# A change to a kernel

A Trainium2 kernel in raw Bass. Each change is traced through the code before it is run; then its result is given, and at the end why.

## The inputs

From the reference program:

~~~python
kernel_name = 'mk_vit_tower_d1_tok_img768_r4_a41bc5'
~~~

The reference program's inputs, by name, type and shape:

~~~text
x: float32 [16, 3, 96, 96]
L0_tok_conv_w: float32 [192, 3, 16, 16]
L0_tok_conv_b: float32 [192]
L0_tok_pos_table: float32 [1024, 192]
L0_attn_w_in: float32 [576, 192]
L0_attn_w_out: float32 [192, 192]
L0_ffn_Wg: float32 [128, 192]
L0_ffn_e_bias: float32 [128]
L0_ffn_W_gate_up: float32 [128, 192, 928]
L0_ffn_W_down: float32 [128, 464, 192]
L0_ffn_Wsg: float32 [192, 928]
L0_ffn_Wsu: float32 [192, 928]
L0_ffn_Wsd: float32 [928, 192]
~~~

## The kernel

This version passes the check below. Parts that the changes do not touch are left out, as marked.

~~~python
from contextlib import ExitStack
import numpy as np
import concourse.bass as bass
from concourse import mybir
F32 = mybir.dt.float32
BF16 = mybir.dt.bfloat16
I32 = mybir.dt.int32
U32 = mybir.dt.uint32
ALU = mybir.AluOpType
ACT = mybir.ActivationFunctionType
AX = mybir.AxisListType
RMAX = bass.bass_isa.ReduceOp.max
IMAGES, CHANNELS, SIDE, PATCH = 16, 3, 96, 16
GRID = SIDE // PATCH
SEQ = GRID * GRID
TOKENS = IMAGES * SEQ
PIXELS = CHANNELS * PATCH * PATCH
PIX_CHUNKS = PIXELS // 128
D = 192
HALF = D // 2
TABLE_SIDE = 32
BUSY_LOAD, BUSY_NORM, BUSY_BATCH, BUSY_NORM2 = 10, 22, 14, 20
TT = 96
NT = TOKENS // TT
HEADS, HD = 12, 16
HEADS_HALF = HEADS // 2
PAIRS = IMAGES // 2
DVE_PAIRS, POOL_PAIRS = 2, 3
SLOT = 64
ROW = HEADS * SEQ
REP = 3
GROUPS = HEADS // REP
E, TOPK, CAP, INNER = 128, 6, 192, 464
WIDE = 2 * INNER
DOWN_FULL = 3
DOWN_REST = INNER - DOWN_FULL * 128
KEPT_MAX = TOKENS * TOPK
XROWS = KEPT_MAX + TT
XCOLS = D + 2
ITEMS_MAX = E + KEPT_MAX // (TT + 1)
PASSES_MAX = ITEMS_MAX // 2 + 1
STEPS, LAG = 2 * NT, 2
RANKS_STEP, TABLES_STEP = 4, 6
POOL_STEPS = 7
TABLE = ITEMS_MAX + 7
RING = 4
NOWHERE = 65536.0
ROUTE_SCALE = 2.5
MAGIC = 12582912.0
QMAX = 127.0
TINY = 1e-8
EPS = 1e-5
C_IDENT = 0
C_BEFORE = 128
C_ONES = 256
C_POS = 384
C_COUNT = C_POS + TOKENS
C_HEADK = C_COUNT + TABLE
C_HEADV = C_HEADK + HEADS_HALF * SEQ
C_INDEX = C_HEADV + D
C_END = C_INDEX + 3
def constants():
    c = np.zeros((128, C_END), np.float32)
    c[:, C_IDENT:C_IDENT + 128] = np.eye(128)
    c[:, C_BEFORE:C_BEFORE + 128] = np.triu(np.ones((128, 128)), 1)
    c[:, C_ONES:C_ONES + 128] = 1
    for t in range(TOKENS):
        c[t % SEQ, C_POS + t] = 1
    c[SEQ, C_POS:C_POS + TOKENS] = 1
    c[:, C_COUNT:C_COUNT + TABLE] = np.arange(TABLE)
    for p in range(HALF):
        h = p // HD
        c[p, C_HEADK + h * SEQ:C_HEADK + (h + 1) * SEQ] = 1
    for p in range(REP * SEQ):
        for h in range(HEADS):
            if h % REP == p // SEQ:
                c[p, C_HEADV + h * HD:C_HEADV + (h + 1) * HD] = 1
    c[:, C_INDEX] = np.arange(128)
    c[:, C_INDEX + 2] = np.arange(128) + TOKENS
    return c
def table_steps():
    edges = np.arange(1.0 / TABLE_SIDE, 1.0, 1.0 / TABLE_SIDE, dtype=np.float32)
    at = np.arange(0.0, 1.0 - 1e-6, 1.0 / GRID, dtype=np.float32)
    return [int(v) for v in np.searchsorted(edges, at, side="right")]
def vit_tower(nc, patches, conv_w, conv_b, pos_table, w_in, w_out, w_gate, e_bias,
              w_gate_up, w_down, ws_gate, ws_up, ws_down, consts, out):
    steps = table_steps()
    x_rows = nc.dram_tensor("x_rows", [XROWS, XCOLS], F32).ap()
    sums = [nc.dram_tensor(name, [TOKENS + TT, D], F32).ap() for name in ("sums_even", "sums_odd")]
    with ExitStack() as ctx:
        def sem(name):
            return ctx.enter_context(nc.semaphore(name))
        def keep(name, shape, dt=F32):
            return ctx.enter_context(nc.sbuf_tensor(name, shape, dt))
        cst = keep("cst", [128, C_END])
        ident = cst[:, C_IDENT:C_IDENT + 128]
        before = cst[:, C_BEFORE:C_BEFORE + 128]
        ones = cst[:, C_ONES:C_ONES + 128]
        count = cst[:, C_COUNT:C_COUNT + TABLE]
        ident_b = keep("ident_b", [128, 128], BF16)
# ... lines 101 to 104 left out
        bias = keep("bias", [TT, E])
# ... lines 106 to 111 left out
        am = keep("am", [128, 12])
        gm = keep("gm", [128, 12])
        sc = keep("sc", [128, 40])
        magic = keep("magic", [128, 1])
        minus_magic = keep("minus_magic", [128, 1])
        spare = keep("spare", [1, 1])
        idle = keep("idle", [128, 512], BF16)
        ps = ctx.enter_context(nc.psum_tensor("ps", [128, 8, 512], F32))
        def bank_b(i, n):
            return ps[:, i, 0:n // 2].bitcast(BF16)
        with ExitStack() as part:
            def attn(name, shape, dt=F32):
                return part.enter_context(nc.sbuf_tensor(name, shape, dt))
# ... lines 125 to 130 left out
            wi_q = attn("wi_q", [HALF, 2, 3 * D])
            wo = attn("wo", [HALF, 2, D])
            wo_q = attn("wo_q", [HALF, 2, D], BF16)
            qk = attn("qk", [HALF, 4, TOKENS])
            q_q = attn("q_q", [HALF, 2, IMAGES, SLOT], BF16)
            k_q = attn("k_q", [HALF, 2, TOKENS], BF16)
            k_blk = attn("k_blk", [HALF, 2, IMAGES, HEADS_HALF * SEQ], BF16)
            v = attn("v", [REP * SEQ, IMAGES, D])
            v_blk = attn("v_blk", [REP * SEQ, IMAGES, D], BF16)
            s = attn("s", [128, PAIRS, ROW])
            row = attn("row", [128, 4, PAIRS * HEADS])
            a_q = attn("a_q", [128, PAIRS, ROW], BF16)
            aT = attn("aT", [REP * SEQ, PAIRS, GROUPS, 2, SLOT], BF16)
            headk_b = attn("headk_b", [HALF, HEADS_HALF * SEQ], BF16)
            c_t = attn("c_t", [128, PAIRS, D])
            c_q = attn("c_q", [128, PAIRS, D], BF16)
            cT = attn("cT", [HALF, 2, TOKENS], BF16)
            zq = qk[:, 0:2, :].rearrange("p a (b c) -> p (a b) c", c=D)
            y_t = qk[:, 2:4, :].rearrange("p a (b c) -> p (a b) c", c=D)
            z_rep = k_blk[:].rearrange("p c b k -> p (c b k)").bitcast(F32).rearrange("p (c b k) -> p c b k", c=2, b=IMAGES)
            r = v[0:TT, 0:NT, :]
            cen = v[0:TT, NT:2 * NT, :]
            sq = s[0:TT, 0:3, 0:2 * D].rearrange("p a (b c) -> p a b c", b=2)
            bn = s[0:TT, 4, 0:2 * D].rearrange("p (a c) -> p a c", a=2)
            bn2 = s[0:TT, 5, 0:2 * D].rearrange("p (a c) -> p a c", a=2)
        def moe(name, shape, dt=F32):
            return ctx.enter_context(nc.sbuf_tensor(name, shape, dt))
# ... lines 158 to 203 left out
        def col(i, p=128):
            return sc[0:p, i:i + 1]
        ld_conv, ld_pix, ld_const, ld_pos = sem("ld_conv"), [sem(f"ld_pix{i}") for i in range(NT)], sem("ld_const"), sem("ld_pos")
# ... lines 207 to 209 left out
        consts_b = sem("consts_b")
        conv_done, h_ready = sem("conv_done"), sem("h_ready")
        var_ready, std_ready = sem("var_ready"), sem("std_ready")
        zrep_ready = sem("zrep_ready")
        z_ready, zT_done, zT_ready = sem("z_ready"), sem("zT_done"), sem("zT_ready")
        amax, gmax = sem("amax"), sem("gmax")
        scaled = sem("scaled")
        wi_shift, wi_ready, wo_shift, wo_ready = sem("wi_shift"), sem("wi_ready"), sem("wo_shift"), sem("wo_ready")
        proj_done, proj_copied, proj_max = sem("proj_done"), sem("proj_copied"), sem("proj_max")
        qkv_shift, v_rounded, kblk_ready, vblk_ready, q_ready = sem("v_rounded"), sem("qkv_shift"), sem("kblk_ready"), sem("vblk_ready"), sem("q_ready")
        k_ready = sem("k_ready")
        s_done, s_copied, s_max = sem("s_done"), sem("s_copied"), sem("s_max")
        s_shift, s_diff, e_done, a_ready = sem("s_shift"), sem("s_diff"), sem("e_done"), sem("a_ready")
# ... lines 223 to 238 left out
        def both(name):
            return [sem(name + "_even"), sem(name + "_odd")]
# ... lines 241 to 246 left out
        last_loaded, last_added = both("last_loaded"), sem("last_added")
        dve_chain = sem("dve_chain")
        stored = sem("stored")
        def repeat_tokens(engine_copy, kc):
            return engine_copy(z_rep[:, kc, :, :].rearrange("p b (a k) -> p b a k", a=REP),
                               zT[:, kc, :].rearrange("p (b k) -> p b k", b=IMAGES).unsqueeze(2).to_broadcast([HALF, IMAGES, REP, SEQ]))
        def product_ready(n):
            return (sh_in_ready[0], n + 1) if n < POOL_STEPS else (sh_in_ready[1], n - POOL_STEPS + 1)
        block = ctx.enter_context(nc.Block())
# ... lines 256 to 303 left out
        def _(pool):
# ... lines 305 to 310 left out
            n = [0]
            def all_max(first, width=1):
                n[0] += 1
                pool.wait_ge(amax, n[0])
                pool.partition_all_reduce(gm[:, first:first + width], am[:, first:first + width], 128, RMAX).then_inc(gmax, 1)
            all_max(0)
            all_max(1)
            all_max(2)
            all_max(3, 3)
            all_max(6)
            pool.wait_ge(ld_const, 32)
            pool.wait_ge(v_rounded, 1)
            pool.tensor_tensor(v_blk[:], v[:], cst[0:REP * SEQ, C_HEADV:C_HEADV + D].unsqueeze(1).to_broadcast([REP * SEQ, IMAGES, D]),
                               ALU.mult).then_inc(vblk_ready, 1)
            all_max(7)
            for p in range(PAIRS - POOL_PAIRS, PAIRS):
                pool.wait_ge(factor_ready, 1)
                src = s[:, p, :].rearrange("p (h k) -> p h k", h=HEADS)
                pool.tensor_tensor(src, src, row[:, 2, p * HEADS:(p + 1) * HEADS].unsqueeze(2).to_broadcast([128, HEADS, SEQ]), ALU.mult).then_inc(a_by_pool, 1)
            all_max(8)
            all_max(9)
# ... lines 332 to 338 left out
            def shared_product(n):
                pool.wait_ge(sh_silu, n + 1)
                pool.wait_ge(sh_u_ready, n + 1)
                if n >= LAG:
                    pool.wait_ge(sh_T_done, n - LAG + 1)
                pool.tensor_tensor(sh_i[:, n % LAG, :], sh_g[:, n % LAG, :], sh_u[:, n % LAG, :], ALU.mult).then_inc(sh_in_ready[0], 1)
# ... lines 345 to 370 left out
        def _(act):
# ... lines 372 to 389 left out
            for i in range(3):
                act.wait_ge(conv_done, i + 1)
                act.activation(h[:, 2 * i:2 * i + 2, :], ps[0:TT, i, 0:2 * D].rearrange("p (a c) -> p a c", a=2), ACT.Copy).then_inc(h_ready, 1)
            act.wait_ge(var_ready, 1)
            act.activation(nrm[:, 1, :], nrm[:, 0, :], ACT.Sqrt).then_inc(std_ready, 1)
            for g in range(4):
                half, kc = g // 2, g % 2
                act.wait_ge(zT_done, g + 1)
                act.activation(zT[:, kc, half * 288:(half + 1) * 288], ps[0:HALF, 3 + g, 0:288], ACT.Copy).then_inc(zT_ready, 1)
            act.wait_ge(zT_ready, 4)
            repeat_tokens(act.copy, 0).then_inc(zrep_ready, 1)
            for g in range(8):
                m, half = g // 2, g % 2
                act.wait_ge(proj_done, g + 1)
                act.activation(qk[:, m, half * 288:(half + 1) * 288], ps[0:HALF, g, 0:288], ACT.Copy).then_inc(proj_copied, 1)
            for g in range(8):
                act.wait_ge(proj_done, 8 + g + 1)
                act.activation(v[:, 2 * g:2 * g + 2, :], ps[0:REP * SEQ, g, 0:2 * D].rearrange("p (a c) -> p a c", a=2), ACT.Copy).then_inc(proj_copied, 1)
            act.wait_ge(scaled, 4)
            for c in range(2):
                for first, inverse in ((2, K_I), (0, Q_I)):
                    act.activation(qk[:, first + c, :], qk[:, first + c, :], ACT.Identity, bias=magic[0:HALF, :], scale=col(inverse, HALF)).then_inc(qkv_shift, 1)
            act.activation(v[:, :, :], v[:, :, :], ACT.Identity, bias=magic[0:REP * SEQ, :], scale=col(V_I, REP * SEQ)).then_inc(qkv_shift, 1)
            for p in range(PAIRS):
                act.wait_ge(s_done, p + 1)
                act.activation(s[:, p, :], ps[:, p, 0:ROW], ACT.Copy).then_inc(s_copied, 1)
            act.wait_ge(qkv_shift, 5)
            act.activation(v[:, :, :], v[:, :, :], ACT.Identity, bias=minus_magic[0:REP * SEQ, :]).then_inc(v_rounded, 1)
            act.activation(spare[:], zrow[0:1, 0:1], ACT.Exp)
            act.wait_ge(scaled, 5)
            first = DVE_PAIRS * HEADS
            act.activation(row[:, 0, first:], row[:, 0, first:], ACT.Identity, bias=magic[:, :], scale=col(S_I)).then_inc(s_shift, 1)
            for p in range(DVE_PAIRS, PAIRS):
                act.activation(s[:, p, :], s[:, p, :], ACT.Identity, bias=magic[:, :], scale=col(S_I)).then_inc(s_shift, 1)
            for p in range(PAIRS):
                act.wait_ge(s_diff, p + 1)
                act.activation(s[:, p, :], s[:, p, :], ACT.Exp, scale=col(S_S)).then_inc(e_done, 1)
            for p in range(PAIRS):
                act.wait_ge(aT_done, p + 1)
                act.activation(aT[:, p, :, :, 0:SEQ],
                               bank_b(p % 4, 512)[0:REP * SEQ, :].rearrange("p (g i q) -> p g i q", g=GROUPS, i=2)[:, :, :, 0:SEQ],
                               ACT.Copy).then_inc(aT_ready, 1)
            act.wait_ge(scaled, 3)
            act.activation(zq, z[:, :, :], ACT.Identity, bias=magic[0:TT, :], scale=col(Z_I, TT)).then_inc(z_shift, 1)
            act.wait_ge(scaled, 7)
            for p in range(0, PAIRS, 2):
# ... lines 436 to 507 left out
        def _(pe):
            def keep_busy(times):
                for _ in range(times):
                    pe.matmul(ps[:, 7, :], idle[:, 0:128], idle[:, :], start=True, stop=True)
# ... lines 512 to 525 left out
            def turned(src, first_bank, ready, done):
                for g in range(4):
                    half, kc = g // 2, g % 2
                    pe.wait_ge(ready, 3 * half + 3)
                    for j in range(3):
                        mm = pe.transpose(ps[0:HALF, first_bank + g, j * TT:(j + 1) * TT],
                                          src[:, 3 * half + j, kc * HALF:(kc + 1) * HALF], ident[0:TT, 0:TT])
                    mm.then_inc(done, 1)
            pe.wait_ge(ld_const, 32)
            keep_busy(BUSY_NORM)
            turned(z, 3, z_ready, zT_done)
            pe.wait_ge(wi_ready, 1)
            pe.wait_ge(zT_ready, 4)
            for g in range(8):
                m, half = g // 2, g % 2
                for kc in range(2):
                    mm = pe.matmul(ps[0:HALF, g, 0:288], wi_q[:, kc, m * HALF:(m + 1) * HALF],
                                   zT[:, kc, half * 288:(half + 1) * 288], start=(kc == 0), stop=(kc == 1))
                mm.then_inc(proj_done, 1)
            pe.wait_ge(zrep_ready, 2)
            for g in range(8):
                pe.wait_ge(proj_copied, g + 1)
                for b in range(2):
                    img = 2 * g + b
                    for kc in range(2):
                        keys = z_rep[:, kc, img, :]
                        mm = pe.matmul(ps[0:REP * SEQ, g, b * D:(b + 1) * D], keys,
                                       wi_q[:, kc, 2 * D:3 * D], start=(kc == 0), stop=(kc == 1))
                mm.then_inc(proj_done, 1)
            pe.wait_ge(proj_copied, 16)
            for c in range(2):
                pe.wait_ge(q_ready, c + 1)
                pe.wait_ge(kblk_ready, c + 1)
                for p in range(PAIRS):
                    for b in range(2):
                        mm = pe.matmul(ps[b * SLOT:(b + 1) * SLOT, p, c * 216:(c + 1) * 216],
                                       q_q[:, c, 2 * p + b, :], k_blk[:, c, 2 * p + b, :], start=True, stop=True)
                    if c == 1:
                        mm.then_inc(s_done, 1)
            pe.wait_ge(vblk_ready, 1)
            pe.wait_ge(s_copied, PAIRS)
            pe.wait_ge(consts_b, 3)
            for p in range(PAIRS + 1):
                if p < PAIRS:
                    pe.wait_ge(a_ready, p + 1)
# ... lines 571 to 636 left out
            def shared_turn(n):
                pe.wait_ge(*product_ready(n))
                for c in range(DOWN_FULL + 1):
                    rows = 128 if c < DOWN_FULL else DOWN_REST
                    mm = pe.transpose(ps[0:rows, 2, c * TT:(c + 1) * TT], sh_i[:, n % LAG, c * 128:c * 128 + rows], ident[0:TT, 0:TT])
                mm.then_inc(sh_T_done, 1)
            def shared_down(n):
                t, half = n // 2, n % 2
                pe.wait_ge(sh_T_ready, 2 * n + 2)
                if half == 0 and t >= 1:
                    pe.wait_ge(sh_y_ready, t)
                for c in range(DOWN_FULL + 1):
                    rows = 128 if c < DOWN_FULL else DOWN_REST
                    mm = pe.matmul(ps[0:TT, 3, 0:D], sh_iT[0:rows, c, :], sh_d[0:rows, half, c, :],
                                   start=(half == 0 and c == 0), stop=(half == 1 and c == DOWN_FULL))
                mm.then_inc(sh_y_done, 1)
            def ranks():
                for t in range(NT):
                    pe.wait_ge(mask_ready, t + 1)
                    for j in range(t):
                        pe.matmul(ps[0:TT, 6 + t // 4, (t % 4) * E:(t % 4 + 1) * E], ones_b[0:TT, 0:TT], mask[:, j, :], start=(j == 0), stop=False)
                    pe.matmul(ps[0:TT, 6 + t // 4, (t % 4) * E:(t % 4 + 1) * E], before_b[0:TT, 0:TT], mask[:, t, :], start=(t == 0), stop=True)
                pe.wait_ge(sig_ready, 2)
                for t in range(NT):
                    mm = pe.matmul(ps[:, 5, 0:1], mask[:, t, :], ones_b[0:TT, 0:1], start=(t == 0), stop=(t == NT - 1))
                mm.then_inc(rank_done, 1)
            def bases():
                pe.wait_ge(kept_ready, 1)
                pe.matmul(ps[0:TT, 5, 128:256], kept_b[:, :], before_b[:, :], start=True, stop=True)
                pe.matmul(ps[:, 5, 256:260], before_b[:, :], ecol_b[:, :], start=True, stop=True).then_inc(base_done, 1)
            def tables():
                pe.wait_ge(hot_ready, 1)
                for dst, value in ((ps[0:1, 4, 0:TABLE], 0), (ps[0:1, 5, 0:TABLE], 1)):
                    for second in range(2):
                        pe.matmul(dst, ecol[:, 8 + 4 * second + value:9 + 4 * second + value], oh[:, second, :],
                                  start=(second == 0), stop=(second == 1))
                pe.matmul(ps[0:1, 5, 256:256 + TABLE], ecol[:, 10:11], oh[:, 2, :], start=True, stop=True)
                pe.matmul(ps[0:1, 4, 256:256 + TABLE], ecol[:, 11:12], oh[:, 3, :], start=True, stop=True)
                pe.matmul(ps[0:1, 6, 0:2], ones[:, 0:1], ecol[:, 4:6], start=True, stop=True)
                pe.matmul(ps[0:TT, 7, 0:TABLE], lim_col[:, 0, :], oh[:, 0, :], start=True, stop=False)
                pe.matmul(ps[0:TT, 7, 0:TABLE], lim_col[:, 1, :], oh[:, 1, :], start=False, stop=True).then_inc(table_done, 1)
# ... lines 678 to 697 left out
            def turn_x(j, done):
                for kc in range(2):
                    mm = pe.transpose(ps[0:HALF, 4, kc * TT:(kc + 1) * TT], xt[:, j, kc * HALF:(kc + 1) * HALF], ident[0:TT, 0:TT])
                mm.then_inc(done, 1)
# ... lines 702 to 741 left out
        def _(dve):
            chain = [0]
            def link(ins):
                chain[0] += 1
                ins.then_inc(dve_chain, 1)
                dve.wait_ge(dve_chain, chain[0])
            scales = [0]
            def scale(first, unit, size, inverse, n):
                scales[0] += 1
                dve.wait_ge(gmax, n)
                if unit is None:
                    link(dve.tensor_scalar(col(T0), gm[:, first:first + 1], TINY, None, ALU.max))
                else:
                    link(dve.tensor_scalar(col(T0), gm[:, first:first + 1], col(unit), TINY, ALU.mult, ALU.max))
                link(dve.tensor_scalar(col(size), col(T0), 1.0 / QMAX, None, ALU.mult))
                link(dve.reciprocal(col(inverse), col(size)))
                if unit is not None:
                    link(dve.tensor_tensor(col(inverse), col(inverse), col(unit), ALU.mult))
            def root(var, std, t1, t2, n):
                dve.wait_ge(std_ready, n)
                link(dve.reciprocal(t1, std))
                link(dve.scalar_tensor_tensor(t2, t1, -0.5, var, ALU.mult, ALU.mult))
                link(dve.tensor_tensor(t2, t2, t1, ALU.mult))
                link(dve.scalar_tensor_tensor(t2, t2, 1.5, t1, ALU.add, ALU.mult))
# ... lines 766 to 778 left out
            dve.tensor_scalar(wo_q[:], wo[:], MAGIC, None, ALU.subtract).then_inc(wo_ready, 1)
            dve.wait_ge(ld_const, 32)
            dve.tensor_copy(ident_b[:], ident).then_inc(consts_b, 1)
            dve.tensor_copy(before_b[:], before).then_inc(consts_b, 1)
            dve.tensor_copy(ones_b[:], ones).then_inc(consts_b, 1)
            link(dve.tensor_copy(headk_b[:], cst[0:HALF, C_HEADK:C_HEADK + HEADS_HALF * SEQ]))
            def layer_norm(dst, ready, n):
                for t in range(NT):
                    if n == 1:
                        dve.wait_ge(h_ready, t // 2 + 1)
                    ins = dve.bn_stats(stat[:, t, :], h[:, t, :])
                link(ins)
                for t in range(NT):
                    ins = dve.bn_aggr(mv[:, t, :], stat[:, t, :])
                link(ins)
                dve.tensor_scalar(nrm[:, 0, :], mv[:, :, 1], EPS, None, ALU.add).then_inc(var_ready, 1)
                root(nrm[:, 0, :], nrm[:, 1, :], nrm[:, 2, :], nrm[:, 3, :], n)
                for t in range(NT):
                    dve.tensor_scalar(dst[:, t, :], h[:, t, :], mv[:, t, 0:1], nrm[:, 3, t:t + 1], ALU.subtract, ALU.mult).then_inc(ready, 1)
            layer_norm(z, z_ready, 1)
            dve.wait_ge(z_ready, NT)
            dve.tensor_reduce(am[0:TT, 2:3], z[:], AX.XY, ALU.max, apply_absolute_value=True).then_inc(amax, 1)
            scale(2, None, Z_S, Z_I, 3)
            dve.sem_inc(scaled, 1)
            dve.wait_ge(zT_ready, 4)
            repeat_tokens(dve.tensor_copy, 1).then_inc(zrep_ready, 1)
            for g in range(8):
                dve.wait_ge(proj_copied, g + 1)
                dve.tensor_reduce(row[0:HALF, 0, g:g + 1], qk[:, g // 2, (g % 2) * 288:(g % 2 + 1) * 288], AX.X, ALU.max, apply_absolute_value=True).then_inc(proj_max, 1)
            for g in range(8):
                dve.wait_ge(proj_copied, 8 + g + 1)
                dve.tensor_reduce(row[0:REP * SEQ, 0, 8 + g:9 + g], v[:, 2 * g:2 * g + 2, :], AX.XY, ALU.max, apply_absolute_value=True).then_inc(proj_max, 1)
            dve.wait_ge(proj_max, 16)
            dve.tensor_reduce(am[0:HALF, 3:5], row[0:HALF, 0, 0:8].rearrange("p (a b) -> p a b", a=2), AX.X, ALU.max)
            dve.tensor_reduce(am[0:REP * SEQ, 5:6], row[0:REP * SEQ, 0, 8:16], AX.X, ALU.max).then_inc(amax, 1)
            dve.wait_ge(gmax, 4)
            three = [sc[:, i:i + 3] for i in (T0, Q_S, Q_I)]
            link(dve.tensor_scalar(three[0], gm[:, 3:6], col(WI_S), TINY, ALU.mult, ALU.max))
            link(dve.tensor_scalar(three[1], three[0], 1.0 / QMAX, None, ALU.mult))
            dve.scalar_tensor_tensor(col(S_U), col(Q_S), 1.0 / float(np.sqrt(HD)), col(K_S), ALU.mult, ALU.mult)
            link(dve.reciprocal(three[2], three[1]))
            dve.tensor_scalar(three[2], three[2], col(WI_S), None, ALU.mult).then_inc(scaled, 1)
            for c in range(2):
                dve.wait_ge(qkv_shift, 2 * c + 1)
                link(dve.tensor_scalar(k_q[:, c, :], qk[:, 2 + c, :], MAGIC, None, ALU.subtract))
                dve.tensor_tensor(k_blk[:, c, :, :].rearrange("p b (h k) -> p b h k", h=HEADS_HALF),
                                  k_q[:, c, :].rearrange("p (b k) -> p b k", b=IMAGES).unsqueeze(2).to_broadcast([HALF, IMAGES, HEADS_HALF, SEQ]),
                                  headk_b[:].rearrange("p (h k) -> p h k", h=HEADS_HALF).unsqueeze(1).to_broadcast([HALF, IMAGES, HEADS_HALF, SEQ]),
                                  ALU.mult).then_inc(kblk_ready, 1)
                dve.wait_ge(qkv_shift, 2 * c + 2)
                dve.tensor_scalar(q_q[:, c, :, 0:SEQ], qk[:, c, :].rearrange("p (b s) -> p b s", s=SEQ),
                                  MAGIC, None, ALU.subtract).then_inc(q_ready, 1)
            for p in range(PAIRS):
                dve.wait_ge(s_copied, p + 1)
                src = s[:, p, :].rearrange("p (h k) -> p h k", h=HEADS)
                dve.tensor_reduce(row[:, 0, p * HEADS:(p + 1) * HEADS], src, AX.X, ALU.max)
                dve.tensor_reduce(row[:, 1, p * HEADS:(p + 1) * HEADS], src, AX.X, ALU.min).then_inc(s_max, 1)
            dve.wait_ge(s_max, PAIRS)
            dve.tensor_reduce(am[:, 6:7], row[:, 0:2, :], AX.XY, ALU.max, apply_absolute_value=True).then_inc(amax, 1)
            scale(6, S_U, S_S, S_I, 5)
            dve.sem_inc(scaled, 1)
            heads = lambda x, i, p: x[:, i, p * HEADS:(p + 1) * HEADS].unsqueeze(2).to_broadcast([128, HEADS, SEQ])
            first = DVE_PAIRS * HEADS
# ... lines 842 to 851 left out
            link(ins)
            link(dve.reciprocal(row[:, 3, :], row[:, 2, :]))
            dve.tensor_reduce(am[:, 7:8], row[:, 3, :], AX.X, ALU.max).then_inc(amax, 1)
            scale(7, None, A_S, A_I, 6)
            dve.tensor_scalar(row[:, 2, :], row[:, 3, :], col(A_I), None, ALU.mult).then_inc(factor_ready, 1)
            dve.wait_ge(factor_ready, 1)
            for p in range(PAIRS + 1):
# ... lines 859 to 875 left out
                ins = dve.tensor_reduce(row[:, 0, p // 2:p // 2 + 1], ps[:, 4 + p // 2, 0:2 * D], AX.X, ALU.max, apply_absolute_value=True)
            link(ins)
            dve.tensor_reduce(am[:, 8:9], row[:, 0, 0:4], AX.X, ALU.max).then_inc(amax, 1)
            scale(8, C_U, C_S, C_I, 7)
            link(dve.tensor_tensor(col(Y_U), col(C_S), col(WO_S), ALU.mult))
            dve.sem_inc(scaled, 1)
            for p in range(0, PAIRS, 2):
                dve.wait_ge(c_shift, p // 2 + 1)
                dve.tensor_scalar(c_q[:, p:p + 2, :], c_t[:, p:p + 2, :], MAGIC, None, ALU.subtract).then_inc(c_ready, 1)
            dve.wait_ge(z_shift, 1)
            dve.tensor_scalar(zq, zq, MAGIC, col(Z_S, TT), ALU.subtract, ALU.mult).then_inc(zq_ready, 1)
            for i in range(3):
                dve.wait_ge(y_done, i + 1)
                ins = dve.tensor_reduce(row[0:TT, 1, i:i + 1], ps[0:TT, 4 + i, 0:2 * D], AX.X, ALU.max, apply_absolute_value=True)
            link(ins)
            dve.tensor_reduce(am[0:TT, 9:10], row[0:TT, 1, 0:3], AX.X, ALU.max).then_inc(amax, 1)
            scale(9, Y_U, Y_S, Y_I, 8)
            dve.sem_inc(scaled, 1)
            dve.wait_ge(zq_ready, 1)
            for i in range(3):
# ... lines 896 to 902 left out
            for i in range(3):
                two = slice(2 * i, 2 * i + 2)
                dve.tensor_tensor(cen[:, two, :], r[:, two, :], bn[:, 0, :].unsqueeze(1).to_broadcast([TT, 2, D]), ALU.subtract).then_inc(cen_ready, 1)
            dve.wait_ge(sq_done, 1)
            dve.tensor_scalar(bn[:, 0, :], ps[0:TT, 6, 0:D], 1.0 / TOKENS, EPS, ALU.mult, ALU.add).then_inc(var_ready, 1)
            root(bn[:, 0, :], bn[:, 1, :], bn2[:, 0, :], bn2[:, 1, :], 2)
            link(dve.tensor_tensor(cen, cen, bn2[:, 1, :].unsqueeze(1).to_broadcast([TT, NT, D]), ALU.mult))
            dve.tensor_reduce(am[0:TT, 10:11], cen, AX.XY, ALU.max, apply_absolute_value=True).then_inc(amax, 1)
            scale(10, None, R_S, R_I, 9)
            dve.sem_inc(scaled, 1)
            link(dve.tensor_scalar(cen, cen, col(R_I, TT), MAGIC, ALU.mult, ALU.add))
            link(dve.tensor_scalar(y_t, cen, MAGIC, col(R_S, TT), ALU.subtract, ALU.mult))
            link(dve.tensor_tensor(h[:], h[:], y_t, ALU.add))
            layer_norm(z2, z2_ready, 3)
            def shared_product(n):
                dve.wait_ge(sh_silu, n + 1)
                dve.wait_ge(sh_gu_done, 2 * n + 2)
                dve.wait_ge(sh_T_done, n - LAG + 1)
                dve.tensor_tensor(sh_i[:, n % LAG, :], sh_g[:, n % LAG, :], ps[0:TT, 1, 0:INNER], ALU.mult).then_inc(sh_in_ready[1], 1)
# ... lines 922 to 943 left out
            def chosen(slot, values):
                return dve.tensor_tensor(pick[:, slot, :, :], eq[:, t, :, :],
                                         values[:, t, :].unsqueeze(1).to_broadcast([TT, TOPK, E]), ALU.mult)
# ... lines 947 to 1062 left out
_NAMES = ["patches", "conv_w", "conv_b", "pos_table", "w_in", "w_out", "w_gate", "e_bias",
          "w_gate_up", "w_down", "ws_gate", "ws_up", "ws_down", "consts"]
def kernel(x, L0_tok_conv_w, L0_tok_conv_b, L0_tok_pos_table, L0_attn_w_in, L0_attn_w_out, L0_ffn_Wg,
# ... lines 1066 to 1068 left out
    def halves(w):
        return np.ascontiguousarray(np.asarray(w).T.reshape(2, HALF, -1).transpose(1, 0, 2))
# ... lines 1071 to 1082 left out
    for name, a in zip(_NAMES, values):
        arrays[f"in_{name}"] = np.ascontiguousarray(a)
        args.append(nc.dram_tensor(f"in_{name}", a.shape, mybir.dt.from_np(a.dtype), kind="ExternalInput").ap())
    out = nc.dram_tensor("out_h", (IMAGES, SEQ, D), F32, kind="ExternalOutput").ap()
# ... lines 1087 to 1090 left out
~~~

## The check

Each version is built for the chip and then run in the instruction-level simulator with its race detector on. The run must end, and the outputs must be finite and agree with the reference within bounds. A version can fail by a data race, a semaphore race, a deadlock, NaN or inf, wrong values, a read of memory that it has not written, or a refusal by the build. The simulator fills memory that was never written with NaN and refuses most reads of bytes that still belong to an earlier tile. The race detector takes semaphore waits and drains, with what follows from them, as order. Queue order serves between TensorE's matmuls and transposes, except in the row-tile case below; on another engine it does not order a compute instruction's write after an earlier compute instruction's read, whatever the distance. It also counts as data races, when nothing orders them, two engines on one PSUM bank and 32-partition quadrant, reads included; two matmuls from different row tiles of one tiling mode into one bank and quadrant; and two Pool instructions in which different Q7 cores both read or both write the same 16 partitions, the cores being counted from each operand's start partition. A wait on an engine's compute instruction covers its earlier compute instructions. Most reads of SBUF or PSUM bytes last written under another tensor's name are refused, padding included.

## Change 1, to the kernel above

~~~diff
--- before.py
+++ after.py
@@ -57,7 +57,7 @@
 C_COUNT = C_POS + TOKENS
 C_HEADK = C_COUNT + TABLE
 C_HEADV = C_HEADK + HEADS_HALF * SEQ
-C_INDEX = C_HEADV + D
+C_INDEX = C_HEADV + REP * SEQ
 C_END = C_INDEX + 3
 def constants():
     c = np.zeros((128, C_END), np.float32)
@@ -71,10 +71,7 @@
     for p in range(HALF):
         h = p // HD
         c[p, C_HEADK + h * SEQ:C_HEADK + (h + 1) * SEQ] = 1
-    for p in range(REP * SEQ):
-        for h in range(HEADS):
-            if h % REP == p // SEQ:
-                c[p, C_HEADV + h * HD:C_HEADV + (h + 1) * HD] = 1
+        c[p, C_HEADV + h % REP * SEQ:C_HEADV + (h % REP + 1) * SEQ] = 1
     c[:, C_INDEX] = np.arange(128)
     c[:, C_INDEX + 2] = np.arange(128) + TOKENS
     return c
@@ -131,25 +128,28 @@
             wi_q = attn("wi_q", [HALF, 2, 3 * D])
             wo = attn("wo", [HALF, 2, D])
             wo_q = attn("wo_q", [HALF, 2, D], BF16)
-            qk = attn("qk", [HALF, 4, TOKENS])
+            qkv = attn("qkv", [HALF, 6, TOKENS])
+            qk = qkv[:, 0:4, :]
+            v_q = attn("v_q", [HALF, 2, TOKENS], BF16)
+            v_rep = attn("v_rep", [HALF, 2, IMAGES, REP * SEQ], BF16)
             q_q = attn("q_q", [HALF, 2, IMAGES, SLOT], BF16)
             k_q = attn("k_q", [HALF, 2, TOKENS], BF16)
             k_blk = attn("k_blk", [HALF, 2, IMAGES, HEADS_HALF * SEQ], BF16)
-            v = attn("v", [REP * SEQ, IMAGES, D])
+            sums_in = attn("sums_in", [TT, 2, NT, D])
             v_blk = attn("v_blk", [REP * SEQ, IMAGES, D], BF16)
             s = attn("s", [128, PAIRS, ROW])
             row = attn("row", [128, 4, PAIRS * HEADS])
             a_q = attn("a_q", [128, PAIRS, ROW], BF16)
             aT = attn("aT", [REP * SEQ, PAIRS, GROUPS, 2, SLOT], BF16)
             headk_b = attn("headk_b", [HALF, HEADS_HALF * SEQ], BF16)
+            headv_b = attn("headv_b", [HALF, REP * SEQ], BF16)
             c_t = attn("c_t", [128, PAIRS, D])
             c_q = attn("c_q", [128, PAIRS, D], BF16)
             cT = attn("cT", [HALF, 2, TOKENS], BF16)
             zq = qk[:, 0:2, :].rearrange("p a (b c) -> p (a b) c", c=D)
             y_t = qk[:, 2:4, :].rearrange("p a (b c) -> p (a b) c", c=D)
-            z_rep = k_blk[:].rearrange("p c b k -> p (c b k)").bitcast(F32).rearrange("p (c b k) -> p c b k", c=2, b=IMAGES)
-            r = v[0:TT, 0:NT, :]
-            cen = v[0:TT, NT:2 * NT, :]
+            r = sums_in[:, 0, :, :]
+            cen = sums_in[:, 1, :, :]
             sq = s[0:TT, 0:3, 0:2 * D].rearrange("p a (b c) -> p a b c", b=2)
             bn = s[0:TT, 4, 0:2 * D].rearrange("p (a c) -> p a c", a=2)
             bn2 = s[0:TT, 5, 0:2 * D].rearrange("p (a c) -> p a c", a=2)
@@ -210,13 +210,14 @@
         consts_b = sem("consts_b")
         conv_done, h_ready = sem("conv_done"), sem("h_ready")
         var_ready, std_ready = sem("var_ready"), sem("std_ready")
-        zrep_ready = sem("zrep_ready")
         z_ready, zT_done, zT_ready = sem("z_ready"), sem("zT_done"), sem("zT_ready")
         amax, gmax = sem("amax"), sem("gmax")
         scaled = sem("scaled")
         wi_shift, wi_ready, wo_shift, wo_ready = sem("wi_shift"), sem("wi_ready"), sem("wo_shift"), sem("wo_ready")
         proj_done, proj_copied, proj_max = sem("proj_done"), sem("proj_copied"), sem("proj_max")
-        qkv_shift, v_rounded, kblk_ready, vblk_ready, q_ready = sem("v_rounded"), sem("qkv_shift"), sem("kblk_ready"), sem("vblk_ready"), sem("q_ready")
+        qk_shift, kblk_ready, q_ready = sem("qk_shift"), sem("kblk_ready"), sem("q_ready")
+        v_scaled, v_shift, v_rounded = sem("v_scaled"), sem("v_shift"), sem("v_rounded")
+        vrep_ready, v_turned, vblk_ready = sem("vrep_ready"), sem("v_turned"), sem("vblk_ready")
         k_ready = sem("k_ready")
         s_done, s_copied, s_max = sem("s_done"), sem("s_copied"), sem("s_max")
         s_shift, s_diff, e_done, a_ready = sem("s_shift"), sem("s_diff"), sem("e_done"), sem("a_ready")
@@ -247,9 +248,6 @@
         last_loaded, last_added = both("last_loaded"), sem("last_added")
         dve_chain = sem("dve_chain")
         stored = sem("stored")
-        def repeat_tokens(engine_copy, kc):
-            return engine_copy(z_rep[:, kc, :, :].rearrange("p b (a k) -> p b a k", a=REP),
-                               zT[:, kc, :].rearrange("p (b k) -> p b k", b=IMAGES).unsqueeze(2).to_broadcast([HALF, IMAGES, REP, SEQ]))
         def product_ready(n):
             return (sh_in_ready[0], n + 1) if n < POOL_STEPS else (sh_in_ready[1], n - POOL_STEPS + 1)
         block = ctx.enter_context(nc.Block())
@@ -316,12 +314,16 @@
             all_max(0)
             all_max(1)
             all_max(2)
-            all_max(3, 3)
+            all_max(3, 2)
+            all_max(5)
             all_max(6)
-            pool.wait_ge(ld_const, 32)
-            pool.wait_ge(v_rounded, 1)
-            pool.tensor_tensor(v_blk[:], v[:], cst[0:REP * SEQ, C_HEADV:C_HEADV + D].unsqueeze(1).to_broadcast([REP * SEQ, IMAGES, D]),
-                               ALU.mult).then_inc(vblk_ready, 1)
+            pool.wait_ge(consts_b, 4)
+            for kc in range(2):
+                pool.wait_ge(v_rounded, kc + 1)
+                pool.tensor_tensor(v_rep[:, kc, :, :].rearrange("p b (a k) -> p b a k", a=REP),
+                                   v_q[:, kc, :].rearrange("p (b k) -> p b k", b=IMAGES).unsqueeze(2).to_broadcast([HALF, IMAGES, REP, SEQ]),
+                                   headv_b[:].rearrange("p (a k) -> p a k", a=REP).unsqueeze(1).to_broadcast([HALF, IMAGES, REP, SEQ]),
+                                   ALU.mult).then_inc(vrep_ready, 1)
             all_max(7)
             for p in range(PAIRS - POOL_PAIRS, PAIRS):
                 pool.wait_ge(factor_ready, 1)
@@ -396,25 +398,27 @@
                 half, kc = g // 2, g % 2
                 act.wait_ge(zT_done, g + 1)
                 act.activation(zT[:, kc, half * 288:(half + 1) * 288], ps[0:HALF, 3 + g, 0:288], ACT.Copy).then_inc(zT_ready, 1)
-            act.wait_ge(zT_ready, 4)
-            repeat_tokens(act.copy, 0).then_inc(zrep_ready, 1)
-            for g in range(8):
+            def out_of_psum(g):
                 m, half = g // 2, g % 2
                 act.wait_ge(proj_done, g + 1)
-                act.activation(qk[:, m, half * 288:(half + 1) * 288], ps[0:HALF, g, 0:288], ACT.Copy).then_inc(proj_copied, 1)
+                act.activation(qkv[:, m, half * 288:(half + 1) * 288], ps[0:HALF, g % 8, 0:288], ACT.Copy).then_inc(proj_copied, 1)
             for g in range(8):
-                act.wait_ge(proj_done, 8 + g + 1)
-                act.activation(v[:, 2 * g:2 * g + 2, :], ps[0:REP * SEQ, g, 0:2 * D].rearrange("p (a c) -> p a c", a=2), ACT.Copy).then_inc(proj_copied, 1)
+                out_of_psum(g)
             act.wait_ge(scaled, 4)
             for c in range(2):
                 for first, inverse in ((2, K_I), (0, Q_I)):
-                    act.activation(qk[:, first + c, :], qk[:, first + c, :], ACT.Identity, bias=magic[0:HALF, :], scale=col(inverse, HALF)).then_inc(qkv_shift, 1)
-            act.activation(v[:, :, :], v[:, :, :], ACT.Identity, bias=magic[0:REP * SEQ, :], scale=col(V_I, REP * SEQ)).then_inc(qkv_shift, 1)
+                    act.activation(qkv[:, first + c, :], qkv[:, first + c, :], ACT.Identity, bias=magic[0:HALF, :], scale=col(inverse, HALF)).then_inc(qk_shift, 1)
+                if c == 0:
+                    for g in range(8, 12):
+                        out_of_psum(g)
             for p in range(PAIRS):
                 act.wait_ge(s_done, p + 1)
                 act.activation(s[:, p, :], ps[:, p, 0:ROW], ACT.Copy).then_inc(s_copied, 1)
-            act.wait_ge(qkv_shift, 5)
-            act.activation(v[:, :, :], v[:, :, :], ACT.Identity, bias=minus_magic[0:REP * SEQ, :]).then_inc(v_rounded, 1)
+            act.wait_ge(v_scaled, 1)
+            act.activation(qkv[:, 4:6, :], qkv[:, 4:6, :], ACT.Identity, bias=magic[0:HALF, :], scale=col(V_I, HALF)).then_inc(v_shift, 1)
+            act.wait_ge(v_shift, 1)
+            for kc in range(2):
+                act.activation(v_q[:, kc, :], qkv[:, 4 + kc, :], ACT.Identity, bias=minus_magic[0:HALF, :]).then_inc(v_rounded, 1)
             act.activation(spare[:], zrow[0:1, 0:1], ACT.Exp)
             act.wait_ge(scaled, 5)
             first = DVE_PAIRS * HEADS
@@ -424,6 +428,9 @@
             for p in range(PAIRS):
                 act.wait_ge(s_diff, p + 1)
                 act.activation(s[:, p, :], s[:, p, :], ACT.Exp, scale=col(S_S)).then_inc(e_done, 1)
+            for i in range(4):
+                act.wait_ge(v_turned, i + 1)
+                act.activation(v_blk[:, 4 * i:4 * i + 4, :], bank_b(4 + i, 4 * D)[0:REP * SEQ, :].rearrange("p (b c) -> p b c", b=4), ACT.Copy).then_inc(vblk_ready, 1)
             for p in range(PAIRS):
                 act.wait_ge(aT_done, p + 1)
                 act.activation(aT[:, p, :, :, 0:SEQ],
@@ -536,23 +543,15 @@
             turned(z, 3, z_ready, zT_done)
             pe.wait_ge(wi_ready, 1)
             pe.wait_ge(zT_ready, 4)
-            for g in range(8):
+            for g in range(12):
                 m, half = g // 2, g % 2
+                if g >= 8:
+                    pe.wait_ge(proj_copied, g - 7)
                 for kc in range(2):
-                    mm = pe.matmul(ps[0:HALF, g, 0:288], wi_q[:, kc, m * HALF:(m + 1) * HALF],
+                    mm = pe.matmul(ps[0:HALF, g % 8, 0:288], wi_q[:, kc, m * HALF:(m + 1) * HALF],
                                    zT[:, kc, half * 288:(half + 1) * 288], start=(kc == 0), stop=(kc == 1))
                 mm.then_inc(proj_done, 1)
-            pe.wait_ge(zrep_ready, 2)
-            for g in range(8):
-                pe.wait_ge(proj_copied, g + 1)
-                for b in range(2):
-                    img = 2 * g + b
-                    for kc in range(2):
-                        keys = z_rep[:, kc, img, :]
-                        mm = pe.matmul(ps[0:REP * SEQ, g, b * D:(b + 1) * D], keys,
-                                       wi_q[:, kc, 2 * D:3 * D], start=(kc == 0), stop=(kc == 1))
-                mm.then_inc(proj_done, 1)
-            pe.wait_ge(proj_copied, 16)
+            pe.wait_ge(proj_copied, 12)
             for c in range(2):
                 pe.wait_ge(q_ready, c + 1)
                 pe.wait_ge(kblk_ready, c + 1)
@@ -562,9 +561,16 @@
                                        q_q[:, c, 2 * p + b, :], k_blk[:, c, 2 * p + b, :], start=True, stop=True)
                     if c == 1:
                         mm.then_inc(s_done, 1)
-            pe.wait_ge(vblk_ready, 1)
             pe.wait_ge(s_copied, PAIRS)
-            pe.wait_ge(consts_b, 3)
+            pe.wait_ge(consts_b, 4)
+            for img in range(IMAGES):
+                for kc in range(2):
+                    pe.wait_ge(vrep_ready, 2)
+                    at = img % 4 * D + kc * HALF
+                    mm = pe.transpose(bank_b(4 + img // 4, 4 * D)[0:REP * SEQ, at:at + HALF], v_rep[:, kc, img, :], ident_b[0:HALF, 0:HALF])
+                if img % 4 == 3:
+                    mm.then_inc(v_turned, 1)
+            pe.wait_ge(vblk_ready, 4)
             for p in range(PAIRS + 1):
                 if p < PAIRS:
                     pe.wait_ge(a_ready, p + 1)
@@ -781,6 +787,7 @@
             dve.tensor_copy(ident_b[:], ident).then_inc(consts_b, 1)
             dve.tensor_copy(before_b[:], before).then_inc(consts_b, 1)
             dve.tensor_copy(ones_b[:], ones).then_inc(consts_b, 1)
+            dve.tensor_copy(headv_b[:], cst[0:HALF, C_HEADV:C_HEADV + REP * SEQ]).then_inc(consts_b, 1)
             link(dve.tensor_copy(headk_b[:], cst[0:HALF, C_HEADK:C_HEADK + HEADS_HALF * SEQ]))
             def layer_norm(dst, ready, n):
                 for t in range(NT):
@@ -800,42 +807,45 @@
             dve.tensor_reduce(am[0:TT, 2:3], z[:], AX.XY, ALU.max, apply_absolute_value=True).then_inc(amax, 1)
             scale(2, None, Z_S, Z_I, 3)
             dve.sem_inc(scaled, 1)
-            dve.wait_ge(zT_ready, 4)
-            repeat_tokens(dve.tensor_copy, 1).then_inc(zrep_ready, 1)
+            def largest(g):
+                dve.wait_ge(proj_copied, g + 1)
+                dve.tensor_reduce(row[0:HALF, 0, g:g + 1], qkv[:, g // 2, (g % 2) * 288:(g % 2 + 1) * 288], AX.X, ALU.max, apply_absolute_value=True).then_inc(proj_max, 1)
             for g in range(8):
-                dve.wait_ge(proj_copied, g + 1)
-                dve.tensor_reduce(row[0:HALF, 0, g:g + 1], qk[:, g // 2, (g % 2) * 288:(g % 2 + 1) * 288], AX.X, ALU.max, apply_absolute_value=True).then_inc(proj_max, 1)
-            for g in range(8):
-                dve.wait_ge(proj_copied, 8 + g + 1)
-                dve.tensor_reduce(row[0:REP * SEQ, 0, 8 + g:9 + g], v[:, 2 * g:2 * g + 2, :], AX.XY, ALU.max, apply_absolute_value=True).then_inc(proj_max, 1)
-            dve.wait_ge(proj_max, 16)
-            dve.tensor_reduce(am[0:HALF, 3:5], row[0:HALF, 0, 0:8].rearrange("p (a b) -> p a b", a=2), AX.X, ALU.max)
-            dve.tensor_reduce(am[0:REP * SEQ, 5:6], row[0:REP * SEQ, 0, 8:16], AX.X, ALU.max).then_inc(amax, 1)
+                largest(g)
+            dve.wait_ge(proj_max, 8)
+            dve.tensor_reduce(am[0:HALF, 3:5], row[0:HALF, 0, 0:8].rearrange("p (a b) -> p a b", a=2), AX.X, ALU.max).then_inc(amax, 1)
             dve.wait_ge(gmax, 4)
-            three = [sc[:, i:i + 3] for i in (T0, Q_S, Q_I)]
-            link(dve.tensor_scalar(three[0], gm[:, 3:6], col(WI_S), TINY, ALU.mult, ALU.max))
-            link(dve.tensor_scalar(three[1], three[0], 1.0 / QMAX, None, ALU.mult))
+            two = [sc[:, i:i + 2] for i in (T0, Q_S, Q_I)]
+            link(dve.tensor_scalar(two[0], gm[:, 3:5], col(WI_S), TINY, ALU.mult, ALU.max))
+            link(dve.tensor_scalar(two[1], two[0], 1.0 / QMAX, None, ALU.mult))
             dve.scalar_tensor_tensor(col(S_U), col(Q_S), 1.0 / float(np.sqrt(HD)), col(K_S), ALU.mult, ALU.mult)
-            link(dve.reciprocal(three[2], three[1]))
-            dve.tensor_scalar(three[2], three[2], col(WI_S), None, ALU.mult).then_inc(scaled, 1)
+            link(dve.reciprocal(two[2], two[1]))
+            dve.tensor_scalar(two[2], two[2], col(WI_S), None, ALU.mult).then_inc(scaled, 1)
             for c in range(2):
-                dve.wait_ge(qkv_shift, 2 * c + 1)
+                dve.wait_ge(qk_shift, 2 * c + 1)
                 link(dve.tensor_scalar(k_q[:, c, :], qk[:, 2 + c, :], MAGIC, None, ALU.subtract))
                 dve.tensor_tensor(k_blk[:, c, :, :].rearrange("p b (h k) -> p b h k", h=HEADS_HALF),
                                   k_q[:, c, :].rearrange("p (b k) -> p b k", b=IMAGES).unsqueeze(2).to_broadcast([HALF, IMAGES, HEADS_HALF, SEQ]),
                                   headk_b[:].rearrange("p (h k) -> p h k", h=HEADS_HALF).unsqueeze(1).to_broadcast([HALF, IMAGES, HEADS_HALF, SEQ]),
                                   ALU.mult).then_inc(kblk_ready, 1)
-                dve.wait_ge(qkv_shift, 2 * c + 2)
+                dve.wait_ge(qk_shift, 2 * c + 2)
                 dve.tensor_scalar(q_q[:, c, :, 0:SEQ], qk[:, c, :].rearrange("p (b s) -> p b s", s=SEQ),
                                   MAGIC, None, ALU.subtract).then_inc(q_ready, 1)
+            for g in range(8, 12):
+                largest(g)
+            dve.wait_ge(proj_max, 12)
+            dve.tensor_reduce(am[0:HALF, 5:6], row[0:HALF, 0, 8:12], AX.X, ALU.max).then_inc(amax, 1)
             for p in range(PAIRS):
+                if p == 1:
+                    scale(5, WI_S, V_S, V_I, 5)
+                    dve.sem_inc(v_scaled, 1)
                 dve.wait_ge(s_copied, p + 1)
                 src = s[:, p, :].rearrange("p (h k) -> p h k", h=HEADS)
                 dve.tensor_reduce(row[:, 0, p * HEADS:(p + 1) * HEADS], src, AX.X, ALU.max)
                 dve.tensor_reduce(row[:, 1, p * HEADS:(p + 1) * HEADS], src, AX.X, ALU.min).then_inc(s_max, 1)
             dve.wait_ge(s_max, PAIRS)
             dve.tensor_reduce(am[:, 6:7], row[:, 0:2, :], AX.XY, ALU.max, apply_absolute_value=True).then_inc(amax, 1)
-            scale(6, S_U, S_S, S_I, 5)
+            scale(6, S_U, S_S, S_I, 6)
             dve.sem_inc(scaled, 1)
             heads = lambda x, i, p: x[:, i, p * HEADS:(p + 1) * HEADS].unsqueeze(2).to_broadcast([128, HEADS, SEQ])
             first = DVE_PAIRS * HEADS
@@ -852,7 +862,7 @@
             link(ins)
             link(dve.reciprocal(row[:, 3, :], row[:, 2, :]))
             dve.tensor_reduce(am[:, 7:8], row[:, 3, :], AX.X, ALU.max).then_inc(amax, 1)
-            scale(7, None, A_S, A_I, 6)
+            scale(7, None, A_S, A_I, 7)
             dve.tensor_scalar(row[:, 2, :], row[:, 3, :], col(A_I), None, ALU.mult).then_inc(factor_ready, 1)
             dve.wait_ge(factor_ready, 1)
             for p in range(PAIRS + 1):
@@ -876,7 +886,7 @@
                 ins = dve.tensor_reduce(row[:, 0, p // 2:p // 2 + 1], ps[:, 4 + p // 2, 0:2 * D], AX.X, ALU.max, apply_absolute_value=True)
             link(ins)
             dve.tensor_reduce(am[:, 8:9], row[:, 0, 0:4], AX.X, ALU.max).then_inc(amax, 1)
-            scale(8, C_U, C_S, C_I, 7)
+            scale(8, C_U, C_S, C_I, 8)
             link(dve.tensor_tensor(col(Y_U), col(C_S), col(WO_S), ALU.mult))
             dve.sem_inc(scaled, 1)
             for p in range(0, PAIRS, 2):
@@ -889,7 +899,7 @@
                 ins = dve.tensor_reduce(row[0:TT, 1, i:i + 1], ps[0:TT, 4 + i, 0:2 * D], AX.X, ALU.max, apply_absolute_value=True)
             link(ins)
             dve.tensor_reduce(am[0:TT, 9:10], row[0:TT, 1, 0:3], AX.X, ALU.max).then_inc(amax, 1)
-            scale(9, Y_U, Y_S, Y_I, 8)
+            scale(9, Y_U, Y_S, Y_I, 9)
             dve.sem_inc(scaled, 1)
             dve.wait_ge(zq_ready, 1)
             for i in range(3):
@@ -908,7 +918,7 @@
             root(bn[:, 0, :], bn[:, 1, :], bn2[:, 0, :], bn2[:, 1, :], 2)
             link(dve.tensor_tensor(cen, cen, bn2[:, 1, :].unsqueeze(1).to_broadcast([TT, NT, D]), ALU.mult))
             dve.tensor_reduce(am[0:TT, 10:11], cen, AX.XY, ALU.max, apply_absolute_value=True).then_inc(amax, 1)
-            scale(10, None, R_S, R_I, 9)
+            scale(10, None, R_S, R_I, 10)
             dve.sem_inc(scaled, 1)
             link(dve.tensor_scalar(cen, cen, col(R_I, TT), MAGIC, ALU.mult, ALU.add))
             link(dve.tensor_scalar(y_t, cen, MAGIC, col(R_S, TT), ALU.subtract, ALU.mult))
~~~

### Trace

1. Hunks, in order.
- `C_INDEX = C_HEADV + REP * SEQ`: the mask shrinks from 192 to 108 columns, and it is now filled inside the `p in range(HALF)` loop.
- Buffers: `qk` becomes a view of `qkv` [96, 6, 576]. `v_q`, `v_rep`, `headv_b` and `sums_in` are new; `v` and `z_rep` are gone.
- Semaphores: `zrep_ready` and `qkv_shift` are dropped; `qk_shift`, `v_scaled`, `v_shift`, `vrep_ready` and `v_turned` are added.
- Pool: `all_max(3, 2)`, `all_max(5)`, and the product into `v_rep`.
- ACT: `out_of_psum`, a V rounding split in two, and four copies into `v_blk` from banks 4 to 7.
- PE: 12 projection groups on banks `g % 8`, then 32 bf16 transposes into banks 4 to 7.
- DVE: a `headv_b` copy, `largest(g)`, a Q/K scale of width 2, `scale(5, ...)` moved into the `s_copied` loop at `p == 1`, and all later gmax counts one higher.

2. Is the mask right? `h % REP * SEQ` is (h mod 3)·36. For p = 0 (h = 0) the columns are 0..35, for p = 48 (h = 3) again 0..35, and for p = 95 (h = 5) 72..107. The second half holds heads 6..11, and 6 mod 3 is 0, so one mask serves both halves. After the transpose, row a·36+k of `v_blk` holds only heads with head mod 3 = a, as the old mask gave. The three index columns follow `C_INDEX` by name. Closed.

3. PE projection. `pe.wait_ge(proj_copied, g - 7)`: g = 8 waits for 1 and writes bank 0, whose copy is number 0; g = 11 waits for 4 and writes bank 3. The ACT reads of those banks are finished. ACT reads g = 8..11 after `proj_done` 9..12. The score matmuls wait for `proj_copied` 12, so banks 0 to 3 have been read. The removed `zrep_ready` wait guarded only `z_rep`, which no longer exists.

4. Can ACT, DVE and PE stall on each other here? ACT shifts K0 and Q0 (`qk_shift` 1, 2), copies groups 8..11, then shifts K1 and Q1 (3, 4). DVE waits for 1, 2, 3, 4 in that order, then for `proj_copied` 9..12. PE groups 8..11 need only copies 1..4, which precede `scaled` 4. No cycle.

5. Scale counts. Pool's n is 4 for columns 3:5, 5 for column 5 and 6 for column 6, and DVE raises amax in that order. DVE waits gmax 4, 5, 6, then 7, 8, 9, 10. `scaled` is raised to 4 by the Q/K step and to 5 after `scale(6, ...)`; V uses `v_scaled`. V_S = T0/127 and V_I = WI_S/V_S are the old formulas. Closed.

6. V rounding on ACT. The in-place shift of `qkv[:, 4:6, :]` waits for `v_scaled`, which comes after `gmax` 5, hence after amax 5 and after the `proj_max` 12 wait, so the DVE reads and ACT's own copies are complete. The subtraction waits for `v_shift`, and Pool waits `v_rounded` kc+1 and `consts_b` 4, the last increment being the `headv_b` copy. All operands of the Pool product are in SBUF.

7. Transposes. Each input is [96, 108] bf16 and the output is [108, 96] bf16 at element `img % 4 * 192 + kc * 96`. That start is 4-byte aligned and the count is even, which is the form the Trainium skill's PSUM page says lands in place for 2-byte transposes. The last is image 15, kc = 1, at 672..767 of 768, inside the bank. Banks 4 to 7 last held scores, and `s_copied` 8 precedes. ACT copies after `v_turned` i+1, and PE then waits for `vblk_ready` 4. ACT reaches those copies after the Exp loop, whose `s_diff` does not need these transposes by any printed line. No deadlock seen.

8. `row` reuse on DVE is the next place. `largest(8)` to `largest(11)` write `row[0:HALF, 0, 8:12]`, and `dve.wait_ge(proj_max, 12)` orders those writes before
`dve.tensor_reduce(am[0:HALF, 5:6], row[0:HALF, 0, 8:12], AX.X, ALU.max).then_inc(amax, 1)`.
That instruction reads columns 8..11 on partitions 0..95. The loop then begins. At p = 0 the `if p == 1` branch is skipped; DVE waits `s_copied` 1 and issues `dve.tensor_reduce(row[:, 0, p * HEADS:(p + 1) * HEADS], src, ...)`, which writes row 0, columns 0..11, on all 128 partitions. Columns 8..11 on partitions 0..95 overlap the read.

9. Does some wait between the two follow from the read? The only one is `dve.wait_ge(s_copied, 1)`. Going back: `s_copied` 1 comes from ACT after `s_done` 1; PE raises that after `q_ready` 2, `kblk_ready` 2 and `proj_copied` 12. The last DVE instruction among these is the c = 1 `q_q` write, which precedes `largest(8)`. The ACT chain needs `scaled` 4, still earlier. None requires the amax increment of the column-5 reduction.

10. The wait that would follow from it is `dve.wait_ge(gmax, n)` inside `scale(5, WI_S, V_S, V_I, 5)`, but that runs at p = 1, after the p = 0 write has been issued. In the earlier version `dve.wait_ge(gmax, 4)` stood directly after the reduction that read `row`, and so covered it; moving the V scale behind the first pair removed that cover. The check states that DVE queue order does not order a write after an earlier read. The Trainium skill's VectorE page likewise says the DRAIN is not a data-visibility fence. The pair is unordered on every schedule.

11. Other uses: at p = 1 the columns are 12..23, not touched by the V maxima. Columns 0..7, read for Q/K, are covered by gmax 4. The am column-5 write does not overlap the 3:5 that Pool reads. `sums_in` replaces the `v` views for `r` and `cen`; the writes of `r` are left out.

12. Space: 4608 + 2304 + 6912 + 9216 + 216 bytes are added and 12288 removed, about 10.7 KiB more per partition after the smaller `cst`. The total cannot be formed from the printed lines, so the build remains a small uncertainty.

13. Weighing: arithmetic, counts, banks and alignment close. What remains is the write-after-read on `row[0:96, 0, 8:12]` between the column-5 reduction and the first pair's maximum, both on DVE. It does not depend on timing for its lack of order, and values would probably still come out right. The forecast is a data race reported by the detector.

Verdict before the run: it fails with a data race (chance of passing: 7 in 100).

### Result

The version failed with a data race.

~~~text
RaceCondition: Single-core race (core 0)
WRITE(row) without proper synchronization with prior op READ(row) which is DVE instruction #68, but this WRITE is only synchronized with DVE instructions through #67.
Prior Instruction I-1900 : DVE TensorReduce wait:S[proj_max]>=12 out=[dt.float32@am_set+5:[[12, 96], [1, 1]]] in=[dt.float32@row_set+8:[[384, 96], [1, 4]]] op=AluOpType.max axis=AxisListType.X  update:S[amax]++1
Current Instruction I-1902 : DVE TensorReduce wait:S[s_copied]>=1 out=[dt.float32@row_set:[[384, 128], [1, 12]]] in=[dt.float32@s_set:[[3456, 128], [36, 12], [1, 36]]] op=AluOpType.max axis=AxisListType.X 
~~~

## Trying a fix

Steps 8 to 10 found this fault. Instruction I-1900 is the `am[0:HALF, 5:6]` reduction reading columns 8 to 11 on 96 partitions, and DVE instruction #68; I-1902 writes columns 0 to 11 at p = 0, ordered only through #67. Moving the V maxima to columns 12 to 15 keeps the deferred scale.

~~~diff
--- before.py
+++ after.py
@@ -810,5 +810,6 @@
             def largest(g):
                 dve.wait_ge(proj_copied, g + 1)
-                dve.tensor_reduce(row[0:HALF, 0, g:g + 1], qkv[:, g // 2, (g % 2) * 288:(g % 2 + 1) * 288], AX.X, ALU.max, apply_absolute_value=True).then_inc(proj_max, 1)
+                at = g if g < 8 else g + 4
+                dve.tensor_reduce(row[0:HALF, 0, at:at + 1], qkv[:, g // 2, (g % 2) * 288:(g % 2 + 1) * 288], AX.X, ALU.max, apply_absolute_value=True).then_inc(proj_max, 1)
             for g in range(8):
                 largest(g)
@@ -835,5 +836,5 @@
                 largest(g)
             dve.wait_ge(proj_max, 12)
-            dve.tensor_reduce(am[0:HALF, 5:6], row[0:HALF, 0, 8:12], AX.X, ALU.max).then_inc(amax, 1)
+            dve.tensor_reduce(am[0:HALF, 5:6], row[0:HALF, 0, 12:16], AX.X, ALU.max).then_inc(amax, 1)
             for p in range(PAIRS):
                 if p == 1:
~~~

The p = 0 writes now end at column 11, clear of the V maxima. Columns 12 to 15 are first overwritten at p = 1, after `scale(5, ...)` has waited for `gmax` 5, which follows from `amax` 5 and so from the read. Columns 0 to 7 stay covered by `gmax` 4. No count or buffer size changes. The remaining risk is a second fault further on, in the transposes, the `sums_in` views or left-out lines, which this early race hid. Chance of passing: 83 in 100.

The patched version passed the check.

The run confirms the diagnosis and the forecast, and no second fault showed; the patched version was not run on a chip. The patch cures the fault for the check by separation: columns 12 to 15 are rewritten only after the `gmax` 5 wait. It adds no wait and gives up nothing, so `scale(5, ...)` stays behind the first pair. The printed code shows no other place to mend.

## Why change 1 failed

The rule is the check's: queue order on VectorE does not order a write after an earlier read.

In the first kernel `dve.wait_ge(gmax, 4)` followed the same kind of reduction and covered its read before any later `row` write.

A chip is likely unharmed: the Trainium skill's VectorE page describes a measured stale case that is a read after a write, and its TensorE page gives VectorE a strict FIFO. Not run.

On a chip. Only the checker objects to this; by the code and the pages no harm to the result on a chip follows (not run).

The trace in hindsight. Steps 8 to 10 decided it: the overlap on columns 8 to 11, and the `gmax` wait that comes only at p = 1.

Step 12 is false: "about 10.7 KiB more per partition after the smaller `cst`". The listed buffers give 23256 - 12288 = 10968 bytes, which is 10.7 KiB before `cst`; its 84 dropped columns take off 336, leaving 10632 bytes, about 10.4 KiB.

Step 10's appeal to the DRAIN warning is weak support: that measurement concerns a read after a write. The check's own rule carries the step.

Step 7's absence of a stall rested partly on left-out lines, as did step 12's total. The patched version's pass settles space and deadlock for the check.

To carry over. When a wait, or a computation that contains one, is moved past a reuse of scratch, find which wait used to cover the last read of that scratch. Check that it, or another wait or drain that follows from the read, still comes before the next write to the same bytes, even where both instructions are on one queue other than TensorE's.
